# A change to a kernel

A Trainium2 kernel in raw Bass. Each change is traced through the code before it is run; then its result is given, and at the end why.

## The inputs

From the reference program:

~~~python
kernel_name = 'mk_conv_preact_d2_conv_nchw768_r2_e7c208'
~~~

The reference program's inputs, by name, type and shape:

~~~text
x: float32 [16, 384, 32, 32]
L0_conv_offset: float32 [48, 2]
~~~

## The kernel

This version passes the check below. Parts that the changes do not touch are left out, as marked.

~~~python
import numpy as np
import concourse.bass as bass
from concourse import mybir
from contextlib import ExitStack
FP32 = mybir.dt.float32
FP16 = mybir.dt.float16
INT32 = mybir.dt.int32
ALU = mybir.AluOpType
ACT = mybir.ActivationFunctionType
AX = mybir.AxisListType
BATCH, CHANNELS, HEIGHT, WIDTH = 16, 384, 32, 32
PIXELS = HEIGHT * WIDTH
OFFSETS = 48
BIND = CHANNELS // OFFSETS
PX_SCALE = 64.0
CT = CHANNELS // 128
GROUP = CHANNELS // 32
EPS = 1e-5
TARGET = 512
ROUND = 12582912.0
FAR = 31.5
HALF_SCALE = 256.0
RING = 12
EXTRA = BATCH - RING
PARTS = [(4, 2), (6, 2), (8, 4), (12, 4)] + [(j, 1) for j in range(EXTRA)]
KEPT = 4
EARLY_AT = 8
TURNS = 10
EARLY_FLIP = 10
DEEP = 3
WIDE = 5
EARLY = 2
FAST = 9
TAPS_X, TAPS_Y = WIDTH, 6
MORE_LINKS = 33
CHUNKS = 8
SUM_PAIRS = [(a, b) for a in range(CT) for b in range(CT) if abs(a - b) <= 1]
BY_TILE = (0, BATCH - 2, BATCH - 1)
G_IOTA, G_DX, G_DY, G_NEAR = 0, 48, 83, 92
G_ROW = G_NEAR + 44
G_COL = G_ROW + CHUNKS
G_SPAN = G_COL + 1
G_INSIDE = G_SPAN + WIDTH + 2
G_EYE = G_INSIDE + WIDTH + 2
G_SUM = G_EYE + 128
G_HAD = G_SUM + 128 * len(SUM_PAIRS)
G_LANE = G_HAD + 128
G_END = G_LANE + 1
G_OWN, G_ALL = G_END, G_END + CT * OFFSETS
SPLIT = (1, 2)
HELD = {1: 4, 2: 3}
PLUS, MINUS, PLUS_TWO, MINUS_TWO = range(4)
def geometry_constants():
    g = np.zeros((128, G_ALL), np.float32)
    p = np.arange(128)
    yi, xi = p // WIDTH, p % WIDTH
    g[:, G_IOTA:G_IOTA + OFFSETS] = np.arange(OFFSETS)
    g[:, G_DX:G_DX + 32] = xi[:, None] - np.arange(32)[None]
    g[:, G_DX + 32:G_DX + 35] = [-1, 0, 1]
    g[:, G_DY:G_DY + 6] = yi[:, None] - np.arange(6)[None] + 1
    g[:, G_DY + 6:G_DY + 9] = [-1, 0, 1]
    g[:, G_NEAR:G_NEAR + 44] = np.abs(g[:, G_DX:G_DX + 44]) <= 1
    g[:, G_ROW:G_ROW + CHUNKS] = 4 * np.arange(CHUNKS)[None] + yi[:, None]
    g[:, G_COL] = xi
    g[:, G_SPAN:G_INSIDE] = np.arange(-1, WIDTH + 1)
    g[:, G_INSIDE + 1:G_INSIDE + 1 + WIDTH] = 1
    g[:, G_EYE:G_EYE + 128] = np.eye(128)
    for n, (a, b) in enumerate(SUM_PAIRS):
        g[:, G_SUM + 128 * n:G_SUM + 128 * (n + 1)] = (128 * b + p[:, None]) // GROUP == (128 * a + p[None]) // GROUP
    g[:, G_HAD:G_HAD + 128] = hadamard()
    own = (128 * np.arange(CT)[None, :, None] + p[:, None, None]) // BIND == np.arange(OFFSETS)[None, None]
    g[:, G_OWN:G_OWN + CT * OFFSETS] = own.reshape(128, -1)
    g[:, G_LANE] = p % BIND
    return g
def hadamard():
    h = np.array([[1.0]], np.float32)
    while h.shape[0] < 128:
        h = np.block([[h, h], [h, -h]])
    return h
def hadamard_constants():
    h = hadamard() / HALF_SCALE
    return np.concatenate([h, -h, 2 * h, -2 * h], axis=1).astype(np.float16)
def place_of(i):
    return (i - EXTRA) % RING
def blocks_in(u):
    return (FAST - u + WIDE - 1) // WIDE
def build(nc, x_pad, offset, geo, had, out):
    ds = bass.ds
    x1_rows = nc.dram_tensor("x1_rows", [CHANNELS, BATCH * PIXELS], FP32).ap()
    stat_rows = nc.dram_tensor("stat_rows", [CHANNELS, BATCH * 2], FP32).ap()
    gn_rows = nc.dram_tensor("gn_rows", [CHANNELS, BATCH * 2], FP32).ap()
    x_bcp = x_pad[:, PIXELS:PIXELS + CHANNELS * PIXELS].rearrange("b (t c n) -> b c t n", t=CT, c=128)
    out_v = out.rearrange("b (t c) h w -> b c t (h w)", t=CT)
    ctx = ExitStack()
    with ctx:
        def sb(name, shape, dt=FP32):
            return ctx.enter_context(nc.sbuf_tensor(name, shape, dt))
        def sem(name):
            return ctx.enter_context(nc.semaphore(name))
        ring = sb("ring", [128, CT, RING, PIXELS])
        blk = sb("blk", [128, 2 * DEEP, PIXELS])
        other_a = sb("other_a", [128, PIXELS])
        parts = sb("parts", [128, 6, 2, PIXELS], FP16)
        geo_sb = sb("geo_sb", [128, G_END])
        had_sb = sb("had_sb", [128, 4, 128], FP16)
        first_w = sb("first_w", [128, 2, 128])
        beta = sb("beta", [128, BATCH])
        off_sb = sb("off_sb", [128, 2 * OFFSETS])
        rank = sb("rank", [128, OFFSETS])
        scrap = sb("scrap", [128, 4])
        count_f = sb("count_f", [128, 1])
        count_i = sb("count_i", [128, 1], INT32)
        sel = sb("sel", [128, FAST, 5])
        norm = sb("norm", [128, FAST, 2])
        view = sb("view", [128, FAST, CHUNKS + 1])
        place = sb("place", [128, FAST, 3], INT32)
        row_f = sb("row_f", [128, 2, CT])
        row_at = sb("row_at", [128, len(PARTS), CT], INT32)
        halfstat = sb("halfstat", [128, 4, CT - 1, 2, 6])
        pivot = sb("pivot", [128, BATCH])
        sums = sb("sums", [128, 2, BATCH])
        stat = sb("stat", [128, CT, BATCH, 2])
        gn = sb("gn", [128, CT, BATCH, 2])
        tmp = sb("tmp", [128, 3, CT, BATCH])
        moment = sb("moment", [128, CT, 2, BATCH])
        blk_gn = sb("blk_gn", [128, FAST, 2])
        blk_half = sb("blk_half", [128, WIDE, 2, 6])
        blk_stat = sb("blk_stat", [128, FAST, 2])
        early = parts[:, :, :, :].rearrange("p a b c -> p (a b c)").bitcast(FP32)
        wide = early[:, 0:OFFSETS * OFFSETS]
        flip = early[:, 0:2 * PIXELS].rearrange("p (u j c) -> p u j c", u=2, c=128)
        conv_w = early[:, OFFSETS * OFFSETS:OFFSETS * OFFSETS + FAST * TAPS_Y * TAPS_X]\
            .rearrange("p (k y x) -> p k y x", k=FAST, y=TAPS_Y)
        spare = OFFSETS * OFFSETS + FAST * TAPS_Y * TAPS_X
        own = early[:, OFFSETS * OFFSETS:OFFSETS * OFFSETS + CT * OFFSETS]
        px = early[:, spare:spare + 5 * OFFSETS].rearrange("p (v f) -> p v f", v=5)
        spare += 5 * OFFSETS
        wk = early[:, spare:spare + 6 * OFFSETS].rearrange("p (v f) -> p v f", v=6)
        spare += 6 * OFFSETS
        taps = early[:, spare:spare + FAST * 44].rearrange("p (k d) -> p k d", k=FAST)
        spare += FAST * 44
        place_f = early[:, spare:spare + FAST * 3].rearrange("p (k d) -> p k d", k=FAST)
        axes = EARLY * 2
        in_view = wk.rearrange("p v f -> p (v f)")[:, 0:axes * (WIDTH + 2)].rearrange("p (k a c) -> p k a c", k=EARLY, a=2)
        product = wk.rearrange("p v f -> p (v f)")[:, axes * (WIDTH + 2):axes * (2 * WIDTH + 2)]\
            .rearrange("p (k a c) -> p k a c", k=EARLY, a=2)
        tap3 = wk.rearrange("p v f -> p (v f)")[:, axes * (2 * WIDTH + 2):axes * (2 * WIDTH + 5)]\
            .rearrange("p (k a c) -> p k a c", k=EARLY, a=2)
        share = early[:, 2 * PIXELS:2 * PIXELS + axes * WIDTH].rearrange("p (k a c) -> p k a c", k=EARLY, a=2)
        aside = [other_a[:, :], early[:, 5 * PIXELS:6 * PIXELS]]
        own_x = [blk[:, 0, :], blk[:, 1, :], blk[:, 2, :], *aside]
        ps = [ctx.enter_context(nc.psum_tensor(f"ps{n}", [128, 2, 512], FP32)) for n in range(4)]
# ... lines 153 to 158 left out
        place_done = sem("place_done")
# ... lines 160 to 167 left out
        x_in = [sem(f"x_in{u}") for u in range(WIDE)]
        shift_in = [sem(f"shift_in{u}") for u in range(DEEP)]
        gn_in = [sem(f"gn_in{k}") for k in range(FAST)]
        centred = sem("centred")
        slope_ready = sem("slope_ready")
        mean_share = sem("mean_share")
        partial_done = sem("partial_done")
        flipped = sem("flipped")
        flip_masked = sem("flip_masked")
        upper_masked = sem("upper_masked")
        convolved = sem("convolved")
        x1_done = sem("x1_done")
        blk_stat_done = sem("blk_stat_done")
        blk_out = [sem(f"blk_out{u}") for u in range(WIDE)]
        xn_done = [sem(f"xn_done{t}") for t in range(CT)]
        first_w_done = sem("first_w_done")
        high_done = {t: sem(f"high_done{t}") for t in SPLIT}
# ... lines 185 to 201 left out
        more_in = sem("more_in")
        more_centred = sem("more_centred")
        more_flipped = sem("more_flipped")
# ... lines 205 to 210 left out
        def bc(ap, shape):
            return ap.broadcast_to(shape)
        def scaled(n, t):
            return blk[:, 2 * (t - 1) + n % 2, :]
        spare_parts = blk[:, 4, :].bitcast(FP16).rearrange("p (a n) -> p a n", a=2)
        def part_of(n, t, part):
            if t == 1:
                return parts[:, n % HELD[1], part, :]
            if n % HELD[2] == 2:
                return spare_parts[:, part, :]
            return parts[:, HELD[1] + n % HELD[2], part, :]
        def low(eng, n, t):
            eng.wait_ge(high_done[t], n + 1)
            eng.tensor_tensor(part_of(n, t, 1), scaled(n, t), part_of(n, t, 0), ALU.subtract).then_inc(low_done[t], 1)
        def fast_blocks_out(eng):
            for u in range(WIDE):
                eng.wait_ge(blk_out[u], 16 * blocks_in(u))
        def gather_part(eng, n, limit, signal):
            first, count = PARTS[n]
            at = place_of(first + BATCH) if first < EXTRA else place_of(first)
            runs = x1_rows[0:limit, :].rearrange("c (g n) -> (c g) n", n=count * PIXELS)
            for t in range(CT):
                eng.indirect_dma_start(ring[:, t, at:at + count, :].rearrange("p b n -> p (b n)"), None,
                                       runs, bass.IndirectOffsetOnAxis(ap=row_at[:, n, t:t + 1], axis=0),
                                       bounds_check=limit * BATCH // count - 1, oob_is_err=False).then_inc(signal, 16)
        def fetch_gn(eng, k):
            at = eng.value_load(place[0:1, k, 0:1], min_val=0, max_val=CHANNELS - BIND)
            eng.dma_start(blk_gn[:, k, :], gn_rows[ds(at, BIND), :].rearrange("c (b k) -> b c k", k=2)).then_inc(gn_in[k], 16)
        @block.sync
        def _(sp):
            sp.dma_start(off_sb[:, :], bc(offset.rearrange("(a f) k -> a (f k)", a=1), [128, 2 * OFFSETS])).then_inc(const_in, 16)
            sp.dma_start(geo_sb[:, :], geo[:, 0:G_END]).then_inc(const_in, 16)
            sp.dma_start(own, geo[:, G_OWN:G_ALL]).then_inc(const_in, 16)
            sp.dma_start(had_sb[:, :, :], had.rearrange("p (s n) -> p s n", s=4)).then_inc(const_in, 16)
            def fetch_shifted(k):
                at = sp.value_load(place[0:1, k, 2:3], min_val=1, max_val=PIXELS * (CHANNELS - BIND + 2) - 1)
                if k >= DEEP:
                    sp.wait_ge(flipped, k - DEEP + 1)
                sp.dma_start(blk[:, DEEP + k % DEEP, :],
                             x_pad[:, ds(at, BIND * PIXELS)].rearrange("b (c n) -> b c n", c=BIND)).then_inc(shift_in[k % DEEP], 16)
            def fetch_plain(k):
                at = sp.value_load(place[0:1, k, 1:2], min_val=PIXELS, max_val=PIXELS * (CHANNELS - BIND + 1))
                if k >= WIDE:
                    sp.wait_ge(blk_stat_done, k - WIDE + 1)
                    sp.wait_ge(blk_out[k % WIDE], 16 * (k // WIDE))
                elif k >= DEEP:
                    sp.wait_ge(x1_done, k - DEEP + 1)
                sp.dma_start(own_x[k % WIDE],
                             x_pad[:, ds(at, BIND * PIXELS)].rearrange("b (c n) -> b c n", c=BIND)).then_inc(x_in[k % WIDE], 16)
            for i in range(BATCH):
                if i >= 4:
                    sp.wait_ge(load_done[i % 4], 16 * (i // 4))
                if i >= RING:
                    sp.wait_ge(stat_done, i - RING + 1)
                    sp.wait_ge(sum_stat_done, i - RING + 1)
                sp.dma_start(ring[:, :, place_of(i), :], x_bcp[i]).then_inc(load_done[i % 4], 16)
                if i == EARLY_AT:
                    sp.wait_ge(place_done, 1)
                    for k in range(EARLY):
                        fetch_shifted(k)
# ... lines 271 to 285 left out
            with sp.If(active > FAST):
                for u in range(WIDE):
                    sp.wait_ge(blk_out[u], 16 * blocks_in(u))
                sp.wait_ge(stat_put, 16 * FAST)
                with sp.Fori(FAST, OFFSETS) as k:
                    m = k - FAST
                    sp.wait_ge(more_placed, 1)
                    sp.sem_clear(more_placed)
                    c_at = sp.value_load(place[0:1, 0, 0:1], min_val=0, max_val=CHANNELS - BIND)
                    x_at = sp.value_load(place[0:1, 0, 1:2], min_val=PIXELS, max_val=PIXELS * (CHANNELS - BIND + 1))
                    s_at = sp.value_load(place[0:1, 0, 2:3], min_val=1, max_val=PIXELS * (CHANNELS - BIND + 2) - 1)
                    sp.dma_start(blk[:, 0, :], x_pad[:, ds(x_at, BIND * PIXELS)].rearrange("b (c n) -> b c n", c=BIND)).then_inc(more_in, 16)
                    sp.dma_start(blk[:, DEEP, :], x_pad[:, ds(s_at, BIND * PIXELS)].rearrange("b (c n) -> b c n", c=BIND)).then_inc(more_in, 16)
                    sp.dma_start(blk_gn[:, 0, :], gn_rows[ds(c_at, BIND), :].rearrange("c (b k) -> b c k", k=2)).then_inc(more_in, 16)
                    sp.wait_ge(more_ready, m + 1)
                    sp.dma_start(x1_rows[ds(k * BIND, BIND), :].rearrange("c (b n) -> b c n", b=BATCH), blk[:, 0, :]).then_inc(more_out, 16)
                    sp.dma_start(stat_rows[ds(c_at, BIND), :].rearrange("c (b k) -> b c k", k=2), blk_stat[:, 0, :]).then_inc(more_out, 16)
            sp.wait_ge(stat_put, 16 * FAST)
            with sp.If(active > FAST):
# ... lines 305 to 307 left out
            def stored(n):
                return 16 * sum(CT if i in BY_TILE else 1 for i in range(n % 2, n + 1, 2))
            def store(n):
                i = n + EXTRA
                if n >= 2:
                    sp.wait_ge(store_done[n % 2], stored(n - 2))
                if n in BY_TILE:
                    for t in (2, 0, 1):
                        sp.wait_ge(result_done[t], n + 1)
                        sp.dma_start(out_v[i % BATCH][:, t, :], ring[:, t, place_of(i), :]).then_inc(store_done[n % 2], 16)
                else:
                    for t in (2, 0, 1):
                        sp.wait_ge(result_done[t], n + 1)
                    sp.dma_start(out_v[i % BATCH], ring[:, :, place_of(i), :]).then_inc(store_done[n % 2], 16)
            def reload(j):
                sp.wait_ge(store_done[j % 2], stored(j))
                sp.dma_start(ring[:, :, j, :], x_bcp[j]).then_inc(reload_done[j], 16)
            for n in range(BATCH):
                if n in (1, EXTRA):
# ... lines 327 to 333 left out
        def _(pool):
            def leave(k, u):
                pool.wait_ge(x1_done, k + 1)
                pool.dma_start(x1_rows[BIND * k:BIND * (k + 1), :].rearrange("c (b n) -> b c n", b=BATCH), own_x[u]).then_inc(blk_out[u], 16)
            image = [128, HEIGHT, WIDTH]
            for k in range(EARLY):
# ... lines 340 to 343 left out
            pool.wait_ge(rank_done, 1)
            pool.wait_ge(place_done, 1)
            for k in range(FAST):
                leave(k, k % WIDE)
# ... lines 348 to 365 left out
        def _(act):
            act.wait_ge(exp_in, 1)
            act.activation(taps[:, :, :], taps[:, :, :], ACT.Exp, scale=-2.0).then_inc(exp_done, 1)
            for i in range(BATCH):
                act.wait_ge(load_done[i % 4], 16 * (i // 4 + 1))
                image = ring[:, CT - 1, place_of(i), :]
                if i >= 1:
                    act.wait_ge(sum_stat_done, i)
                act.activation(pivot[:, i:i + 1], image[:, 0:1], ACT.Copy)
                act.activation(aside[0], image, ACT.Identity,
                               bias=image[:, 0:1], scale=-1.0, accum_out=sums[:, 0, i:i + 1])
                act.activation(aside[1], image, ACT.Square,
                               bias=image[:, 0:1], scale=-1.0, accum_out=sums[:, 1, i:i + 1]).then_inc(sum_stat_done, 1)
                k = i - EARLY_FLIP
                if 0 <= k < EARLY:
                    act.wait_ge(conv_w_done, 1)
                    act.wait_ge(flipped, k + 1)
                    for j in range(CHUNKS):
                        last = act.activation(flip[:, k, j, :], ps[k][:, j // 4, 128 * (j % 4):128 * (j % 4 + 1)],
                                              ACT.Copy, scale=view[:, k, j:j + 1])
                    last.then_inc(flip_masked, 1)
            act.wait_ge(std_in, 1)
            act.activation(tmp[:, 1, :, :], tmp[:, 1, :, :], ACT.Sqrt).then_inc(std_done, 1)
            def centre(k, u):
                act.wait_ge(shift_in[u], 16 * (k // DEEP + 1))
                act.wait_ge(gn_in[k], 16)
                act.activation(blk[:, DEEP + u, :], blk[:, DEEP + u, :], ACT.Identity,
                               bias=blk_gn[:, k, 0:1], scale=1.0).then_inc(centred, 1)
            act.wait_ge(gn_done, 1)
            act.dma_start(stat_rows.rearrange("(t c) n -> c t n", t=CT), stat[:, :, :, :].rearrange("c t b k -> c t (b k)")).then_inc(stat_out, 16)
            act.wait_ge(gn_out, 16)
            fetch_gn(act, EARLY)
            def put_stat(k):
                at = act.value_load(place[0:1, k, 0:1], min_val=0, max_val=CHANNELS - BIND)
                act.wait_ge(blk_stat_done, k + 1)
                act.dma_start(stat_rows[ds(at, BIND), :].rearrange("c (b k) -> b c k", k=2), blk_stat[:, k, :]).then_inc(stat_put, 16)
            def mask_upper(k):
                act.wait_ge(flipped, k + 1)
                act.wait_ge(convolved, k - 1)
                for j in range(CHUNKS // 2):
                    last = act.activation(flip[:, k % 2, j, :], ps[k % 2][:, 0, 128 * j:128 * (j + 1)],
                                          ACT.Copy, scale=view[:, k, j:j + 1])
                last.then_inc(upper_masked, 1)
            for k in range(EARLY, FAST):
                centre(k, k % DEEP)
# ... lines 411 to 417 left out
            for k in range(FAST - DEEP - EARLY, FAST):
                put_stat(k)
            active = act.value_load(count_i[0:1, 0:1], min_val=0, max_val=OFFSETS)
            with act.If(active > FAST):
                with act.Fori(FAST, OFFSETS) as k:
                    m = k - FAST
                    act.wait_ge(more_exp_in, m + 1)
                    act.activation(taps[:, 0:1, :], taps[:, 0:1, :], ACT.Exp, scale=-2.0).then_inc(more_exp_done, 1)
                    act.wait_ge(more_in, 48 * m + 48)
                    act.activation(blk[:, DEEP, :], blk[:, DEEP, :], ACT.Identity,
                                   bias=blk_gn[:, 0, 0:1], scale=1.0).then_inc(more_centred, 1)
            act.wait_ge(std_in, 2)
            act.activation(tmp[:, 1, :, :], tmp[:, 1, :, :], ACT.Sqrt).then_inc(std_done, 1)
            act.wait_ge(gn_done, 2)
            def weigh_first(n):
                if n >= 2:
                    act.wait_ge(product_done[2], n - 1)
                act.activation(first_w[:, n % 2, :], geo_sb[:, G_HAD:G_HAD + 128], ACT.Copy,
                               scale=gn[:, 0, (n + EXTRA) % BATCH, 0:1]).then_inc(first_w_done, 1)
            def normalise(n, t):
                i = n + EXTRA
                if n >= 2:
                    act.wait_ge(low_done[t], n - 1)
                act.activation(scaled(n, t), ring[:, t, place_of(i), :], ACT.Identity,
                               bias=gn[:, t, i % BATCH, 1:2], scale=gn[:, t, i % BATCH, 0:1]).then_inc(xn_done[t], 1)
            def high(n, t):
                if n >= HELD[t]:
                    act.wait_ge(product_done[1 if t == 1 else 0], n - HELD[t] + 1)
                act.wait_ge(xn_done[t], n + 1)
                act.activation(part_of(n, t, 0), scaled(n, t), ACT.Copy).then_inc(high_done[t], 1)
            for n in range(BATCH):
                for part, (first, count) in enumerate(PARTS):
# ... lines 450 to 462 left out
        def _(pe):
            pe.wait_ge(const_in, 64)
            def group_sums(count, bank, values):
                pe.wait_ge(sum_in, count)
                for n, (a, b) in enumerate(SUM_PAIRS):
                    rhs = values(b)
                    width = rhs.shape[-1]
                    last = pe.matmul(ps[0][:, bank, width * a:width * (a + 1)],
                                     geo_sb[:, G_SUM + 128 * n:G_SUM + 128 * (n + 1)], rhs,
                                     start=(n == 0), stop=(n == len(SUM_PAIRS) - 1))
                last.then_inc(sum_done, 1)
            eye = geo_sb[:, G_EYE:G_EYE + 128]
            def transpose_block(pixels, shifted):
                for j in range(CHUNKS):
                    last = pe.transpose(pixels[:, j // 4, 128 * (j % 4):128 * (j % 4 + 1)],
                                        shifted[:, 128 * j:128 * (j + 1)], eye)
                return last
            def convolve_block(sums, pixels, weights):
                for bank in range(2):
                    for j in range(3 * bank, 3 * bank + 5):
                        lo = max(4 * j - 1, 16 * bank)
                        hi = min(4 * j + 5, 16 * bank + 16)
                        last = pe.matmul(sums[:, bank, 32 * (lo - 16 * bank):32 * (hi - 16 * bank)],
                                         pixels[:, j, :], weights[:, lo - (4 * j - 1):hi - (4 * j - 1), :],
                                         start=(j == 3 * bank), stop=(j == 3 * bank + 4), skip_group_check=True)
                return last
            def transposes(k):
                if k < EARLY:
                    pe.wait_ge(shift_in[k], 16)
                else:
                    pe.wait_ge(centred, k - EARLY + 1)
                if k >= 2:
                    pe.wait_ge(flip_masked, k - 1)
                if k >= 2 + EARLY:
                    pe.wait_ge(upper_masked, k - 1 - EARLY)
                transpose_block(ps[k % 2], blk[:, DEEP + k % DEEP, :]).then_inc(flipped, 1)
            def convolve(k):
                pe.wait_ge(flip_masked, k + 1)
                if k >= EARLY:
                    pe.wait_ge(upper_masked, k + 1 - EARLY)
                if 2 <= k < 2 + EARLY:
                    pe.wait_ge(partial_done, k - 1)
                elif k >= 2:
                    pe.wait_ge(x1_done, k - 1)
                convolve_block(ps[2 + k % 2], flip[:, k % 2], conv_w[:, k]).then_inc(convolved, 1)
            def turn_over(count):
                for _ in range(count):
                    pe.matmul(ps[1][:, 1, :], eye, geo_sb[:, G_SUM:G_SUM + 512], start=True, stop=True)
# ... lines 511 to 525 left out
            pe.wait_ge(rank_done, 1)
            active = pe.value_load(count_i[0:1, 0:1], min_val=0, max_val=OFFSETS)
            with pe.If(active > FAST):
                pe.wait_ge(x1_done, FAST)
                with pe.Fori(FAST, OFFSETS) as k:
                    m = k - FAST
                    pe.wait_ge(more_centred, m + 1)
                    transpose_block(ps[0], blk[:, DEEP, :]).then_inc(more_flipped, 1)
                    pe.wait_ge(more_masked, m + 1)
                    pe.wait_ge(more_conv_w, m + 1)
                    convolve_block(ps[2], flip[:, 1], conv_w[:, 0]).then_inc(more_convolved, 1)
            turn_over(TURNS)
            group_sums(3, 0, lambda b: moment[:, b, :, :].rearrange("p k b -> p (k b)"))
            pe.wait_ge(gn_done, 2)
            pe.matmul(ps[3][:, 1, 0:BATCH], geo_sb[:, G_HAD:G_HAD + 128], gn[:, 0, :, 1],
                      start=True, stop=True).then_inc(beta_in, 1)
            def split_product(n, t, sign, ends):
                for part in range(2):
                    for h in range(2):
                        last = pe.matmul(ps[n % 4][:, h, :], had_sb[:, sign, :], part_of(n, t, part)[:, 512 * h:512 * (h + 1)],
                                         start=False, stop=ends and part == 1, skip_group_check=True)
                return last
            def all_three(n):
                pe.wait_ge(first_w_done, n + 1)
                if n >= 4:
                    pe.wait_ge(result_done[1], n - 3)
                for h in range(2):
                    pe.matmul(ps[n % 4][:, h, :], first_w[:, n % 2, :], ring[:, 0, place_of(n + EXTRA), 512 * h:512 * (h + 1)],
                              start=True, stop=False, skip_group_check=True)
                pe.wait_ge(low_done[1], n + 1)
                split_product(n, 1, PLUS, False)
                pe.wait_ge(low_done[2], n + 1)
                split_product(n, 2, MINUS, True).then_inc(product_done[2], 1)
            def last_again(n):
                pe.wait_ge(result_done[2], n + 1)
                split_product(n, 2, PLUS_TWO, True).then_inc(product_done[0], 1)
            def middle_again(n):
                pe.wait_ge(result_done[0], n + 1)
                split_product(n, 1, MINUS_TWO, True).then_inc(product_done[1], 1)
# ... lines 565 to 572 left out
        def _(dve):
            links = [0]
            def link(ins):
                links[0] += 1
                ins.then_inc(dve_link, 1)
                dve.wait_ge(dve_link, links[0])
# ... lines 579 to 603 left out
            link(dve.tensor_scalar(row_f[:, 1, :], row_f[:, 0, :], float(BIND), None, ALU.mult))
            dve.tensor_scalar(row_f[:, 0, :], row_f[:, 1, :], geo_sb[:, G_LANE:G_LANE + 1], None, ALU.add).then_inc(rank_done, 1)
            def slot_parameters(slot_ids, n, link, placed, exp_in, exp_done, exp_count, weighed):
                keep = slice(0, n)
# ... lines 608 to 611 left out
                link(dve.tensor_tensor(hit, bc(rank_v, shape), bc(slot_ids, shape), ALU.is_equal))
                for v in range(5):
                    link(dve.tensor_tensor(pick, hit, bc(px[:, v:v + 1, :], shape), ALU.mult))
                    link(dve.tensor_reduce(sel[:, keep, v], pick, AX.X, ALU.add))
                f, dx, dy = sel[:, keep, 0:1], sel[:, keep, 1:2], sel[:, keep, 2:3]
                link(dve.tensor_scalar(place_f[:, keep, 0:1], f, float(BIND), None, ALU.mult))
                link(dve.tensor_scalar(place_f[:, keep, 1:2], f, float(BIND * PIXELS), float(PIXELS), ALU.mult, ALU.add))
                link(dve.scalar_tensor_tensor(place_f[:, keep, 2:3], dy, -float(WIDTH), dx, ALU.mult, ALU.subtract))
                link(dve.tensor_scalar(place_f[:, keep, 2:3], place_f[:, keep, 2:3], 1.0 - PIXELS, PIXELS - 1.0, ALU.max, ALU.min))
                link(dve.tensor_tensor(place_f[:, keep, 2:3], place_f[:, keep, 2:3], place_f[:, keep, 1:2], ALU.add))
                dve.tensor_copy(place[:, keep, :], place_f[:, keep, :]).then_inc(placed, 1)
                link(dve.tensor_tensor(taps[:, keep, 0:35], bc(geo_sb[:, G_DX:G_DX + 35].rearrange("p (o d) -> p o d", o=1), [128, n, 35]),
                                       bc(sel[:, keep, 3:4], [128, n, 35]), ALU.add))
                link(dve.tensor_tensor(taps[:, keep, 35:44], bc(geo_sb[:, G_DY:G_DY + 9].rearrange("p (o d) -> p o d", o=1), [128, n, 9]),
                                       bc(sel[:, keep, 4:5], [128, n, 9]), ALU.add))
                dve.tensor_tensor(taps[:, keep, :], taps[:, keep, :], taps[:, keep, :], ALU.mult).then_inc(exp_in, 1)
                link(dve.tensor_tensor(view[:, keep, 0:CHUNKS], bc(geo_sb[:, G_ROW:G_ROW + CHUNKS].rearrange("p (o d) -> p o d", o=1), [128, n, CHUNKS]),
# ... lines 629 to 647 left out
            def slot_ids(k, n):
                return geo_sb[:, ds(G_IOTA + k, n)].rearrange("p (k o) -> p k o", o=1)
            slot_parameters(slot_ids(0, FAST), FAST, link, place_done, exp_in, exp_done, 1, conv_w_done)
            for n, (first, count) in enumerate(PARTS):
                last = dve.tensor_scalar(row_at[:, n, :], row_f[:, 0, :], float(BATCH // count), float(first // count), ALU.mult, ALU.add)
            last.then_inc(rows_ready, 1)
            def combine(i):
                dve.wait_ge(stat_done, i + 1)
                for t in range(CT - 1):
                    last = dve.bn_aggr(stat[:, t, i, :], halfstat[:, i % 4, t, :, :].rearrange("p h s -> p (h s)"))
                return last
            def early_shares():
                keep, shape = slice(0, EARLY), [128, EARLY, 2, WIDTH]
                wide_shape = [128, EARLY, 2, WIDTH + 2]
                def const(at):
                    return bc(geo_sb[:, at:at + WIDTH + 2].rearrange("p (k a c) -> p k a c", k=1, a=1), wide_shape)
                link(dve.tensor_tensor(in_view, const(G_SPAN), bc(sel[:, keep, 1:3].rearrange("p k (a o) -> p k a o", o=1), wide_shape), ALU.subtract))
                link(dve.tensor_scalar(in_view, in_view, 15.5, None, ALU.subtract))
                link(dve.tensor_tensor(in_view, in_view, in_view, ALU.mult))
                link(dve.tensor_scalar(in_view, in_view, 256.0, None, ALU.is_lt))
                dve.tensor_tensor(tap3[:, :, 0, :], taps[:, keep, 32:35], bc(norm[:, keep, 0:1], [128, EARLY, 3]), ALU.mult)
                dve.tensor_tensor(tap3[:, :, 1, :], taps[:, keep, 41:44], bc(norm[:, keep, 1:2], [128, EARLY, 3]), ALU.mult)
                link(dve.tensor_tensor(in_view, in_view, const(G_INSIDE), ALU.mult))
                for d in range(3):
                    link(dve.tensor_tensor(product if d else share, in_view[:, :, :, d:d + WIDTH], bc(tap3[:, :, :, d:d + 1], shape), ALU.mult))
                    if d:
                        link(dve.tensor_tensor(share, share, product, ALU.add))
            for i in range(BATCH):
                dve.wait_ge(load_done[i % 4], 16 * (i // 4 + 1))
                if i == EARLY_AT:
                    early_shares()
                for t in range(CT - 1):
                    for h in range(2):
                        last = dve.bn_stats(halfstat[:, i % 4, t, h, :], ring[:, t, place_of(i), 512 * h:512 * (h + 1)])
                last.then_inc(stat_done, 1)
                if i >= 1:
                    combine(i - 1)
            link(combine(BATCH - 1))
            dve.wait_ge(sum_stat_done, BATCH)
            deviation, second_moment = tmp[:, 1, 0, :], tmp[:, 2, 0, :]
# ... lines 688 to 694 left out
            def centre_moments():
                link(dve.tensor_tensor(first_moment, mean, group_mean, ALU.subtract))
                link(dve.tensor_tensor(second_moment, first_moment, first_moment, ALU.mult))
                dve.tensor_tensor(second_moment, second_moment, var, ALU.add).then_inc(sum_in, 1)
            dve.memset(scrap[:, 0:1], 0.0).then_inc(sum_in, 1)
            dve.wait_ge(sum_done, 1)
# ... lines 701 to 703 left out
            dve.wait_ge(sum_done, 2)
            dve.tensor_scalar(variance, by_tile[1], 1.0 / GROUP, EPS, ALU.mult, ALU.add).then_inc(std_in, 1)
            dve.tensor_scalar(gn[:, :, :, 0], group_mean, -1.0, None, ALU.mult)
            dve.wait_ge(std_done, 1)
            link(dve.reciprocal(gn[:, :, :, 1], variance))
            dve.memset(scrap[:, 1:2], 0.0).then_inc(gn_done, 1)
            def mask_pixels(pixels, shifted, k, first):
                return dve.tensor_tensor(pixels[:, first:CHUNKS, :], shifted[:, :, :].rearrange("p a (j c) -> p (a j) c", c=128)[:, first:CHUNKS, :],
                                         bc(view[:, k, first:CHUNKS].rearrange("p (j o) -> p j o", o=1), [128, CHUNKS - first, 128]), ALU.mult)
            def add_displaced(x1, sums, rstd):
                return dve.scalar_tensor_tensor(x1, sums[:, :, :].rearrange("p a n -> p (a n)"), rstd, x1, ALU.mult, ALU.add)
            def mask_block(k):
                dve.wait_ge(flipped, k + 1)
                if k >= 2:
                    dve.wait_ge(convolved, k - 1)
                mask_pixels(flip[:, k % 2], ps[k % 2], k, CHUNKS // 2).then_inc(flip_masked, 1)
            def partial(k):
                u = k % WIDE
                dve.wait_ge(convolved, k + 1)
                dve.wait_ge(x_in[u], 16 * (k // WIDE + 1))
                return add_displaced(own_x[u], ps[2 + k % 2], blk_gn[:, k, 1:2])
            def finish(k):
                u = k % WIDE
                dve.wait_ge(x1_done, k + 1)
                for h in range(2):
                    last = dve.bn_stats(blk_half[:, u, h, :], own_x[u][:, 512 * h:512 * (h + 1)])
                link(last)
                dve.bn_aggr(blk_stat[:, k, :], blk_half[:, u, :, :].rearrange("p h s -> p (h s)")).then_inc(blk_stat_done, 1)
            for k in range(EARLY):
                dve.wait_ge(gn_in[k], 16)
# ... lines 734 to 737 left out
            for k in range(EARLY):
                dve.wait_ge(mean_share, k + 1)
                dve.wait_ge(partial_done, k + 1)
                dve.tensor_tensor(blk[:, k, :], blk[:, k, :], aside[k], ALU.add).then_inc(x1_done, 1)
                finish(k)
                if k == 0:
# ... lines 744 to 750 left out
            with dve.If(active > FAST):
# ... lines 752 to 755 left out
                with dve.Fori(FAST, OFFSETS) as k:
                    m = k - FAST
                    step = [0]
                    def more(ins):
                        step[0] += 1
                        ins.then_inc(more_link, 1)
                        dve.wait_ge(more_link, MORE_LINKS * m + step[0])
                    slot_parameters(slot_ids(k, 1), 1, more, more_placed, more_exp_in, more_exp_done, m + 1, more_conv_w)
                    dve.wait_ge(more_flipped, m + 1)
                    mask_pixels(flip[:, 1], ps[0], 0, 0).then_inc(more_masked, 1)
                    dve.wait_ge(more_convolved, m + 1)
                    more(add_displaced(blk[:, 0, :], ps[2], blk_gn[:, 0, 1:2]))
# ... lines 768 to 770 left out
                    dve.memset(scrap[:, 2:3], 0.0)
                    dve.bn_aggr(blk_stat[:, 0, :], blk_half[:, 0, :, :].rearrange("p h s -> p (h s)")).then_inc(more_ready, 1)
                    dve.wait_ge(more_out, 32 * m + 32)
                    dve.memset(scrap[:, 3:4], 0.0)
# ... lines 775 to 782 left out
            link(dve.tensor_tensor(square, shift, shift, ALU.mult))
            dve.tensor_tensor(variance, variance, square, ALU.subtract).then_inc(std_in, 1)
            link(dve.tensor_tensor(group_mean, group_mean, shift, ALU.add))
            dve.wait_ge(std_done, 2)
# ... lines 787 to 793 left out
            def result(n, m):
                i = n + EXTRA
                dve.wait_ge(product_done[m], n + 1)
                dve.scalar_tensor_tensor(ring[:, m, place_of(i), :], ps[n % 4][:, :, :].rearrange("p a n -> p (a n)"),
                                         beta[:, i % BATCH:i % BATCH + 1], ring[:, m, place_of(i), :],
                                         ALU.add, ALU.add).then_inc(result_done[m], 1)
            for t in SPLIT:
                low(dve, 0, t)
# ... lines 802 to 810 left out
                if n >= 2:
                    result(n - 2, 1)
def kernel(x, L0_conv_offset):
    import concourse.bacc as bacc
    from concourse.bass_utils import run_bass_kernel_spmd
    x = np.ascontiguousarray(x)
    x_pad = np.zeros((BATCH, (CHANNELS + 2) * PIXELS), x.dtype)
    x_pad[:, PIXELS:PIXELS * (CHANNELS + 1)] = x.reshape(BATCH, -1)
    arrays = {"x_pad": x_pad, "offset": np.ascontiguousarray(L0_conv_offset),
              "geo": geometry_constants(), "had": hadamard_constants()}
    nc = bacc.Bacc("TRN2", target_bir_lowering=False, num_devices=1)
    args = [nc.dram_tensor(name, a.shape, mybir.dt.from_np(a.dtype), kind="ExternalInput").ap() for name, a in arrays.items()]
    out = nc.dram_tensor("out", (BATCH, CHANNELS, HEIGHT, WIDTH), FP32, kind="ExternalOutput").ap()
    build(nc, *args, out)
# ... lines 825 to 827 left out
~~~

## The check

Each version is built for the chip and then run in the instruction-level simulator with its race detector on. The run must end, and the outputs must be finite and agree with the reference within bounds. A version can fail by a data race, a semaphore race, a deadlock, NaN or inf, wrong values, a read of memory that it has not written, or a refusal by the build. The simulator fills memory that was never written with NaN and refuses most reads of bytes that still belong to an earlier tile.

## Change 1, to the kernel above

~~~diff
--- before.py
+++ after.py
@@ -13,6 +13,8 @@
 OFFSETS = 48
 BIND = CHANNELS // OFFSETS
 PX_SCALE = 64.0
+GRAIN = 64
+PITCH = PIXELS + GRAIN
 CT = CHANNELS // 128
 GROUP = CHANNELS // 32
 EPS = 1e-5
@@ -32,7 +34,7 @@
 EARLY = 2
 FAST = 9
 TAPS_X, TAPS_Y = WIDTH, 6
-MORE_LINKS = 33
+MORE_LINKS = 37
 CHUNKS = 8
 SUM_PAIRS = [(a, b) for a in range(CT) for b in range(CT) if abs(a - b) <= 1]
 BY_TILE = (0, BATCH - 2, BATCH - 1)
@@ -89,7 +91,7 @@
     x1_rows = nc.dram_tensor("x1_rows", [CHANNELS, BATCH * PIXELS], FP32).ap()
     stat_rows = nc.dram_tensor("stat_rows", [CHANNELS, BATCH * 2], FP32).ap()
     gn_rows = nc.dram_tensor("gn_rows", [CHANNELS, BATCH * 2], FP32).ap()
-    x_bcp = x_pad[:, PIXELS:PIXELS + CHANNELS * PIXELS].rearrange("b (t c n) -> b c t n", t=CT, c=128)
+    x_bcp = x_pad[:, PITCH:PITCH + CHANNELS * PITCH].rearrange("b (t c n) -> b c t n", t=CT, c=128)[:, :, :, 0:PIXELS]
     out_v = out.rearrange("b (t c) h w -> b c t (h w)", t=CT)
     ctx = ExitStack()
     with ctx:
@@ -98,14 +100,15 @@
         def sem(name):
             return ctx.enter_context(nc.semaphore(name))
         ring = sb("ring", [128, CT, RING, PIXELS])
-        blk = sb("blk", [128, 2 * DEEP, PIXELS])
+        blk_room = sb("blk_room", [128, DEEP * (PIXELS + PITCH)])
+        blk = blk_room[:, 0:2 * DEEP * PIXELS].rearrange("p (u n) -> p u n", n=PIXELS)
+        shifted = blk_room[:, DEEP * PIXELS:].rearrange("p (u n) -> p u n", n=PITCH)
         other_a = sb("other_a", [128, PIXELS])
         parts = sb("parts", [128, 6, 2, PIXELS], FP16)
         geo_sb = sb("geo_sb", [128, G_END])
         had_sb = sb("had_sb", [128, 4, 128], FP16)
         first_w = sb("first_w", [128, 2, 128])
         beta = sb("beta", [128, BATCH])
-        off_sb = sb("off_sb", [128, 2 * OFFSETS])
         rank = sb("rank", [128, OFFSETS])
         scrap = sb("scrap", [128, 4])
         count_f = sb("count_f", [128, 1])
@@ -113,10 +116,10 @@
         sel = sb("sel", [128, FAST, 5])
         norm = sb("norm", [128, FAST, 2])
         view = sb("view", [128, FAST, CHUNKS + 1])
-        place = sb("place", [128, FAST, 3], INT32)
+        place = sb("place", [128, FAST, 4], INT32)
         row_f = sb("row_f", [128, 2, CT])
         row_at = sb("row_at", [128, len(PARTS), CT], INT32)
-        halfstat = sb("halfstat", [128, 4, CT - 1, 2, 6])
+        halfstat = sb("halfstat", [128, 2, CT - 1, 2, 6])
         pivot = sb("pivot", [128, BATCH])
         sums = sb("sums", [128, 2, BATCH])
         stat = sb("stat", [128, CT, BATCH, 2])
@@ -137,9 +140,10 @@
         spare += 5 * OFFSETS
         wk = early[:, spare:spare + 6 * OFFSETS].rearrange("p (v f) -> p v f", v=6)
         spare += 6 * OFFSETS
+        off_sb = early[:, spare:spare + 2 * OFFSETS]
         taps = early[:, spare:spare + FAST * 44].rearrange("p (k d) -> p k d", k=FAST)
         spare += FAST * 44
-        place_f = early[:, spare:spare + FAST * 3].rearrange("p (k d) -> p k d", k=FAST)
+        place_f = early[:, spare:spare + FAST * 4].rearrange("p (k d) -> p k d", k=FAST)
         axes = EARLY * 2
         in_view = wk.rearrange("p v f -> p (v f)")[:, 0:axes * (WIDTH + 2)].rearrange("p (k a c) -> p k a c", k=EARLY, a=2)
         product = wk.rearrange("p v f -> p (v f)")[:, axes * (WIDTH + 2):axes * (2 * WIDTH + 2)]\
@@ -243,20 +247,20 @@
             sp.dma_start(own, geo[:, G_OWN:G_ALL]).then_inc(const_in, 16)
             sp.dma_start(had_sb[:, :, :], had.rearrange("p (s n) -> p s n", s=4)).then_inc(const_in, 16)
             def fetch_shifted(k):
-                at = sp.value_load(place[0:1, k, 2:3], min_val=1, max_val=PIXELS * (CHANNELS - BIND + 2) - 1)
+                at = sp.value_load(place[0:1, k, 2:3], min_val=GRAIN, max_val=PITCH * (CHANNELS - BIND + 1) + PIXELS - GRAIN)
                 if k >= DEEP:
                     sp.wait_ge(flipped, k - DEEP + 1)
-                sp.dma_start(blk[:, DEEP + k % DEEP, :],
-                             x_pad[:, ds(at, BIND * PIXELS)].rearrange("b (c n) -> b c n", c=BIND)).then_inc(shift_in[k % DEEP], 16)
+                sp.dma_start(shifted[:, k % DEEP, :],
+                             x_pad[:, ds(at, BIND * PITCH)].rearrange("b (c n) -> b c n", c=BIND)).then_inc(shift_in[k % DEEP], 16)
             def fetch_plain(k):
-                at = sp.value_load(place[0:1, k, 1:2], min_val=PIXELS, max_val=PIXELS * (CHANNELS - BIND + 1))
+                at = sp.value_load(place[0:1, k, 1:2], min_val=PITCH, max_val=PITCH * (CHANNELS - BIND + 1))
                 if k >= WIDE:
                     sp.wait_ge(blk_stat_done, k - WIDE + 1)
                     sp.wait_ge(blk_out[k % WIDE], 16 * (k // WIDE))
                 elif k >= DEEP:
                     sp.wait_ge(x1_done, k - DEEP + 1)
                 sp.dma_start(own_x[k % WIDE],
-                             x_pad[:, ds(at, BIND * PIXELS)].rearrange("b (c n) -> b c n", c=BIND)).then_inc(x_in[k % WIDE], 16)
+                             x_pad[:, ds(at, BIND * PITCH)].rearrange("b (c n) -> b c n", c=BIND)[:, :, 0:PIXELS]).then_inc(x_in[k % WIDE], 16)
             for i in range(BATCH):
                 if i >= 4:
                     sp.wait_ge(load_done[i % 4], 16 * (i // 4))
@@ -292,10 +296,10 @@
                     sp.wait_ge(more_placed, 1)
                     sp.sem_clear(more_placed)
                     c_at = sp.value_load(place[0:1, 0, 0:1], min_val=0, max_val=CHANNELS - BIND)
-                    x_at = sp.value_load(place[0:1, 0, 1:2], min_val=PIXELS, max_val=PIXELS * (CHANNELS - BIND + 1))
-                    s_at = sp.value_load(place[0:1, 0, 2:3], min_val=1, max_val=PIXELS * (CHANNELS - BIND + 2) - 1)
-                    sp.dma_start(blk[:, 0, :], x_pad[:, ds(x_at, BIND * PIXELS)].rearrange("b (c n) -> b c n", c=BIND)).then_inc(more_in, 16)
-                    sp.dma_start(blk[:, DEEP, :], x_pad[:, ds(s_at, BIND * PIXELS)].rearrange("b (c n) -> b c n", c=BIND)).then_inc(more_in, 16)
+                    x_at = sp.value_load(place[0:1, 0, 1:2], min_val=PITCH, max_val=PITCH * (CHANNELS - BIND + 1))
+                    s_at = sp.value_load(place[0:1, 0, 2:3], min_val=GRAIN, max_val=PITCH * (CHANNELS - BIND + 1) + PIXELS - GRAIN)
+                    sp.dma_start(blk[:, 0, :], x_pad[:, ds(x_at, BIND * PITCH)].rearrange("b (c n) -> b c n", c=BIND)[:, :, 0:PIXELS]).then_inc(more_in, 16)
+                    sp.dma_start(shifted[:, 0, :], x_pad[:, ds(s_at, BIND * PITCH)].rearrange("b (c n) -> b c n", c=BIND)).then_inc(more_in, 16)
                     sp.dma_start(blk_gn[:, 0, :], gn_rows[ds(c_at, BIND), :].rearrange("c (b k) -> b c k", k=2)).then_inc(more_in, 16)
                     sp.wait_ge(more_ready, m + 1)
                     sp.dma_start(x1_rows[ds(k * BIND, BIND), :].rearrange("c (b n) -> b c n", b=BATCH), blk[:, 0, :]).then_inc(more_out, 16)
@@ -389,7 +393,8 @@
             def centre(k, u):
                 act.wait_ge(shift_in[u], 16 * (k // DEEP + 1))
                 act.wait_ge(gn_in[k], 16)
-                act.activation(blk[:, DEEP + u, :], blk[:, DEEP + u, :], ACT.Identity,
+                skip = act.value_load(place[0:1, k, 3:4], min_val=0, max_val=GRAIN - 1)
+                act.activation(shifted[:, u, 0:PIXELS], shifted[:, u, ds(skip, PIXELS)], ACT.Identity,
                                bias=blk_gn[:, k, 0:1], scale=1.0).then_inc(centred, 1)
             act.wait_ge(gn_done, 1)
             act.dma_start(stat_rows.rearrange("(t c) n -> c t n", t=CT), stat[:, :, :, :].rearrange("c t b k -> c t (b k)")).then_inc(stat_out, 16)
@@ -424,7 +429,8 @@
                     act.wait_ge(more_exp_in, m + 1)
                     act.activation(taps[:, 0:1, :], taps[:, 0:1, :], ACT.Exp, scale=-2.0).then_inc(more_exp_done, 1)
                     act.wait_ge(more_in, 48 * m + 48)
-                    act.activation(blk[:, DEEP, :], blk[:, DEEP, :], ACT.Identity,
+                    skip = act.value_load(place[0:1, 0, 3:4], min_val=0, max_val=GRAIN - 1)
+                    act.activation(shifted[:, 0, 0:PIXELS], shifted[:, 0, ds(skip, PIXELS)], ACT.Identity,
                                    bias=blk_gn[:, 0, 0:1], scale=1.0).then_inc(more_centred, 1)
             act.wait_ge(std_in, 2)
             act.activation(tmp[:, 1, :, :], tmp[:, 1, :, :], ACT.Sqrt).then_inc(std_done, 1)
@@ -472,10 +478,10 @@
                                      start=(n == 0), stop=(n == len(SUM_PAIRS) - 1))
                 last.then_inc(sum_done, 1)
             eye = geo_sb[:, G_EYE:G_EYE + 128]
-            def transpose_block(pixels, shifted):
+            def transpose_block(pixels, tile, skip=0):
                 for j in range(CHUNKS):
                     last = pe.transpose(pixels[:, j // 4, 128 * (j % 4):128 * (j % 4 + 1)],
-                                        shifted[:, 128 * j:128 * (j + 1)], eye)
+                                        tile[:, ds(skip + 128 * j, 128)], eye)
                 return last
             def convolve_block(sums, pixels, weights):
                 for bank in range(2):
@@ -495,7 +501,8 @@
                     pe.wait_ge(flip_masked, k - 1)
                 if k >= 2 + EARLY:
                     pe.wait_ge(upper_masked, k - 1 - EARLY)
-                transpose_block(ps[k % 2], blk[:, DEEP + k % DEEP, :]).then_inc(flipped, 1)
+                skip = pe.value_load(place[0:1, k, 3:4], min_val=0, max_val=GRAIN - 1) if k < EARLY else 0
+                transpose_block(ps[k % 2], shifted[:, k % DEEP, :], skip).then_inc(flipped, 1)
             def convolve(k):
                 pe.wait_ge(flip_masked, k + 1)
                 if k >= EARLY:
@@ -530,7 +537,7 @@
                 with pe.Fori(FAST, OFFSETS) as k:
                     m = k - FAST
                     pe.wait_ge(more_centred, m + 1)
-                    transpose_block(ps[0], blk[:, DEEP, :]).then_inc(more_flipped, 1)
+                    transpose_block(ps[0], shifted[:, 0, :]).then_inc(more_flipped, 1)
                     pe.wait_ge(more_masked, m + 1)
                     pe.wait_ge(more_conv_w, m + 1)
                     convolve_block(ps[2], flip[:, 1], conv_w[:, 0]).then_inc(more_convolved, 1)
@@ -615,10 +622,14 @@
                     link(dve.tensor_reduce(sel[:, keep, v], pick, AX.X, ALU.add))
                 f, dx, dy = sel[:, keep, 0:1], sel[:, keep, 1:2], sel[:, keep, 2:3]
                 link(dve.tensor_scalar(place_f[:, keep, 0:1], f, float(BIND), None, ALU.mult))
-                link(dve.tensor_scalar(place_f[:, keep, 1:2], f, float(BIND * PIXELS), float(PIXELS), ALU.mult, ALU.add))
+                link(dve.tensor_scalar(place_f[:, keep, 1:2], f, float(BIND * PITCH), float(PITCH), ALU.mult, ALU.add))
                 link(dve.scalar_tensor_tensor(place_f[:, keep, 2:3], dy, -float(WIDTH), dx, ALU.mult, ALU.subtract))
                 link(dve.tensor_scalar(place_f[:, keep, 2:3], place_f[:, keep, 2:3], 1.0 - PIXELS, PIXELS - 1.0, ALU.max, ALU.min))
-                link(dve.tensor_tensor(place_f[:, keep, 2:3], place_f[:, keep, 2:3], place_f[:, keep, 1:2], ALU.add))
+                link(dve.tensor_tensor(place_f[:, keep, 3:4], place_f[:, keep, 2:3], place_f[:, keep, 1:2], ALU.add))
+                link(dve.tensor_scalar(place_f[:, keep, 2:3], place_f[:, keep, 3:4], 1.0 / GRAIN, 0.5 / GRAIN - 0.5, ALU.mult, ALU.add))
+                link(dve.tensor_scalar(place_f[:, keep, 2:3], place_f[:, keep, 2:3], ROUND, None, ALU.add))
+                link(dve.tensor_scalar(place_f[:, keep, 2:3], place_f[:, keep, 2:3], ROUND, float(GRAIN), ALU.subtract, ALU.mult))
+                link(dve.tensor_tensor(place_f[:, keep, 3:4], place_f[:, keep, 3:4], place_f[:, keep, 2:3], ALU.subtract))
                 dve.tensor_copy(place[:, keep, :], place_f[:, keep, :]).then_inc(placed, 1)
                 link(dve.tensor_tensor(taps[:, keep, 0:35], bc(geo_sb[:, G_DX:G_DX + 35].rearrange("p (o d) -> p o d", o=1), [128, n, 35]),
                                        bc(sel[:, keep, 3:4], [128, n, 35]), ALU.add))
@@ -654,7 +665,7 @@
             def combine(i):
                 dve.wait_ge(stat_done, i + 1)
                 for t in range(CT - 1):
-                    last = dve.bn_aggr(stat[:, t, i, :], halfstat[:, i % 4, t, :, :].rearrange("p h s -> p (h s)"))
+                    last = dve.bn_aggr(stat[:, t, i, :], halfstat[:, i % 2, t, :, :].rearrange("p h s -> p (h s)"))
                 return last
             def early_shares():
                 keep, shape = slice(0, EARLY), [128, EARLY, 2, WIDTH]
@@ -678,7 +689,7 @@
                     early_shares()
                 for t in range(CT - 1):
                     for h in range(2):
-                        last = dve.bn_stats(halfstat[:, i % 4, t, h, :], ring[:, t, place_of(i), 512 * h:512 * (h + 1)])
+                        last = dve.bn_stats(halfstat[:, i % 2, t, h, :], ring[:, t, place_of(i), 512 * h:512 * (h + 1)])
                 last.then_inc(stat_done, 1)
                 if i >= 1:
                     combine(i - 1)
@@ -814,8 +825,9 @@
     import concourse.bacc as bacc
     from concourse.bass_utils import run_bass_kernel_spmd
     x = np.ascontiguousarray(x)
-    x_pad = np.zeros((BATCH, (CHANNELS + 2) * PIXELS), x.dtype)
-    x_pad[:, PIXELS:PIXELS * (CHANNELS + 1)] = x.reshape(BATCH, -1)
+    x_pad = np.zeros((BATCH, CHANNELS + 2, PITCH), x.dtype)
+    x_pad[:, 1:CHANNELS + 1, 0:PIXELS] = x.reshape(BATCH, CHANNELS, PIXELS)
+    x_pad = x_pad.reshape(BATCH, -1)
     arrays = {"x_pad": x_pad, "offset": np.ascontiguousarray(L0_conv_offset),
               "geo": geometry_constants(), "had": hadamard_constants()}
     nc = bacc.Bacc("TRN2", target_bir_lowering=False, num_devices=1)
~~~

### Trace

1. Hunks in order.
- Constants: GRAIN 64, PITCH 1088, MORE_LINKS 33 to 37.
- `x_bcp` takes pitch 1088 and keeps 1024.
- `blk` becomes a view of `blk_room`, and `shifted` is a second view. The `off_sb` tensor goes.
- `place` gets 4 columns, `halfstat` 2 slots.
- `off_sb` moves into `early`, on `taps`. `place_f` gets 4 columns.
- `fetch_shifted`, `fetch_plain` and the long loop's DMAs get new bounds and shapes.
- `centre` and the long loop's ACT read at `ds(skip, PIXELS)`.
- PE transposes read `shifted`, with `skip` for k < 2.
- `slot_parameters` gets new place arithmetic.
- `halfstat` indices become `i % 2`. The host pads x per channel.

2. Space, in bytes per partition.
- ring 147456, blk_room 6336*4 = 25344, other_a 4096, parts 24576: 201472.
- geo_sb 1366*4 = 5464, had_sb 1024, first_w 1024, beta 64, rank 192: 209240.
- scrap 16, counts 8, sel 180, norm 72, view 324, place 144, row_f 24, row_at 96: 210104.
- halfstat 192, pivot 64, sums 128, stat 384, gn 384, tmp 576, moment 384, blk_gn 72, blk_half 240, blk_stat 72: 212600.

The Trainium skill's SBUF page leaves about 208 KiB. Rounding each tensor to 32 bytes adds 232, giving 212832. It fits narrowly, and the halved `halfstat` accounts for 192 of the saving.

3. Views. `blk` covers floats 0..6143. `shifted` slots are 3072..4159, 4160..5247 and 5248..6335, ending exactly at 6336. Do they overlap live data? `own_x` uses blk slots 0..2, below 3072. `scaled` reaches blk 3 and `spare_parts` is blk 4 (4096..5119), both first written after `gn_done` 2, when the transposes are finished. The overlap is dead by then.

4. Layout of `early` (6144 floats): wide to 2304, conv_w to 4032, px to 4272, wk to 4560, taps to 4956, place_f now to 4992. ACT writes `aside[1]` at 5120..6143 from its first image, so the wider place_f stays clear. `off_sb` is 4560..4655, the head of taps. Its DMA signals `const_in`. Its readers are among left-out DVE lines before `rank_done`; the printed part of `slot_parameters` reads px and sel, and writes taps only after many links. Whether left-out lines use that region as scratch cannot be seen, but nothing printed does.

5. Place arithmetic. s = 1088(8f+1), d in [-1023, 1023], so at = s+d. Is the floor to 64 exact? At r = 0 the sum is q - 0.4921875, rounding to q; at r = 63 it is q + 0.4921875, also q. q stays near 6400 with fractions of 1/128, under 2^24 steps, so fp32 holds it. ROUND is added in a separate instruction, then `(v - ROUND) * 64`. Smallest: f = 0, d = -1023 gives 65, base 64, skip 1. Largest: 1088*377 + 1023 gives base 1088*377 + 960, skip 63. These equal min_val GRAIN and the stated max_val. The end, 385*1088 + 960, is below 386*1088. Each new step is linked, and the final copy to int32 covers four columns that are all written.

6. Link count. One link is removed and five come in (add, scale, round, unround, subtract): plus 4, and 33 + 4 = 37. `MORE_LINKS * m + step[0]` stays in step on the second trip.

7. DMA shapes. Shifted: source [16, 8, 1088] to 128 partitions of 1088. Plain: [16, 8, 1024] to 1024. `x_bcp[i]` is [128, 3, 1024]. The host array is (386*1088) per batch, with channels from row 1, matching s. Every tail float of `shifted` is written by its DMA, and pads are zeros, so no NaN enters. skip + 1024 is at most 1087, inside 1088. A displaced row may now pick pad zeros where it picked a neighbour channel before; those pixels are outside the image and belong to the view mask, whose computation is partly left out (slot_parameters). In-image pixels have the same values.

8. `centre` writes 0..1023 and reads skip..skip+1023 of the same slot. Does the overlap lose data? The source lies ahead of the destination. The hazard the skill describes belongs to VectorE's 2-port modes; this is ScalarE, at one element per cycle, ascending. Element i is written after i + skip has been read. A start held in a register is element aligned.

9. Who orders the reads of `place[.., 3]`? PE for k = 0, 1: DVE copy, `place_done`, SP wait, DMA, `shift_in[k]`, PE wait, value_load. Its transposes end at 63 + 1024 = 1087, in bounds. ACT for k = 2..8: after `gn_done`, and `fetch_gn` reads place there as well. Long loop: `more_placed`, SP, DMA, `more_in` 48m+48, ACT. DVE rewrites place only after `more_out` 32m+32, which follows `more_ready`, `more_convolved` and `more_centred`; that activation needed the loaded register. Ordered on every trip.

10. Slot reuse in `shifted`: k = 3 reuses slot 0 after `flipped` 1, k = 5 slot 2 after `flipped` 3. `centre`'s tail read precedes `centred`, hence `flipped`. The long loop's slot 0 write follows the `blk_out` totals, reached through `x1_done` of every fast block. Closed.

11. `halfstat`, two slots. Trip 5: bn_stats writes slot 1, then `combine(4)` waits `stat_done` 5 and reads slot 0. Trip 6 writes slot 0. Is that write ordered after `combine(4)`'s read? Only a `load_done` wait stands between them. With four slots, the next write of slot 0 was in trip 8, after `combine(6)` had waited `stat_done` 7, an increment queued behind `combine(4)`. So the semaphore cover is gone. What remains is a write after a read on one engine. The skill calls VectorE's queue strict FIFO and says the next operation, unless it is not held, does not start until the pipe drains; its warning is for a read after a write. Trip 6's bn_stats also streams 512 elements before its result, while bn_aggr reads 12. The read-after-write direction keeps its wait: `combine(i)` waits for `stat_done` i+1. Write against write is covered too: trip 6 comes after the wait for `stat_done` 5. The values are right; a detector that wants a semaphore for same-engine write-after-read would object.

12. Names: `mask_pixels` has a parameter `shifted`, which shadows the view and receives a PSUM tile. `transpose_block` now uses `tile`. fp32 transposes at a register-held offset read SBUF, which PE can read.

13. Weighing. Arithmetic, bounds, links, aliases and space close. The riskiest new access is trip i+1's bn_stats write over the slot `combine(i-1)` just read, closed by the in-order VectorE queue. Unseen `off_sb` readers and the narrow space leave smaller doubts. The forecast is a pass.

Verdict before the run: it passes the check (chance of passing: 77 in 100).

### Result

The version was refused by the build.

~~~text
AssertionError: a register-held lhsT / LDWEIGHTS address is not supported with float32 operands
  line 468, in build: @block.tensor
  line 520, in _: transposes(k)
  line 505, in transposes: transpose_block(ps[k % 2], shifted[:, k % DEEP, :], skip).then_inc(flipped, 1)
  line 483, in transpose_block: last = pe.transpose(pixels[:, j // 4, 128 * (j % 4):128 * (j % 4 + 1)],
~~~

## Trying a fix

The build refuses a float32 stationary operand whose address is in a register. Its trail runs from `transposes(k)` to `pe.transpose` in `transpose_block`. The transposed data is the stationary operand, since a transpose computes in.T @ identity. For k < EARLY the change loads `skip` from `place[0:1, k, 3:4]` and passes `tile[:, ds(skip + 128 * j, 128)]`, so blocks 0 and 1 get a register-held address. Later blocks are moved to offset 0 by `centre` and pass 0, as does the long loop. Swapping the operands would not transpose. A repair must move blocks 0 and 1 to offset 0 before PE reads them, and signal it. ACT can do this after image EARLY_AT, with the same overlapping move as `centre` but no bias, which keeps the aligned fetch.

~~~diff
--- before.py
+++ after.py
@@ -174,4 +174,5 @@
         gn_in = [sem(f"gn_in{k}") for k in range(FAST)]
         centred = sem("centred")
+        early_moved = sem("early_moved")
         slope_ready = sem("slope_ready")
         mean_share = sem("mean_share")
@@ -381,4 +382,9 @@
                 act.activation(aside[1], image, ACT.Square,
                                bias=image[:, 0:1], scale=-1.0, accum_out=sums[:, 1, i:i + 1]).then_inc(sum_stat_done, 1)
+                if i == EARLY_AT:
+                    for k in range(EARLY):
+                        act.wait_ge(shift_in[k], 16)
+                        skip = act.value_load(place[0:1, k, 3:4], min_val=0, max_val=GRAIN - 1)
+                        act.activation(shifted[:, k, 0:PIXELS], shifted[:, k, ds(skip, PIXELS)], ACT.Copy).then_inc(early_moved, 1)
                 k = i - EARLY_FLIP
                 if 0 <= k < EARLY:
@@ -479,8 +485,8 @@
                 last.then_inc(sum_done, 1)
             eye = geo_sb[:, G_EYE:G_EYE + 128]
-            def transpose_block(pixels, tile, skip=0):
+            def transpose_block(pixels, tile):
                 for j in range(CHUNKS):
                     last = pe.transpose(pixels[:, j // 4, 128 * (j % 4):128 * (j % 4 + 1)],
-                                        tile[:, ds(skip + 128 * j, 128)], eye)
+                                        tile[:, 128 * j:128 * (j + 1)], eye)
                 return last
             def convolve_block(sums, pixels, weights):
@@ -495,5 +501,5 @@
             def transposes(k):
                 if k < EARLY:
-                    pe.wait_ge(shift_in[k], 16)
+                    pe.wait_ge(early_moved, k + 1)
                 else:
                     pe.wait_ge(centred, k - EARLY + 1)
@@ -502,6 +508,5 @@
                 if k >= 2 + EARLY:
                     pe.wait_ge(upper_masked, k - 1 - EARLY)
-                skip = pe.value_load(place[0:1, k, 3:4], min_val=0, max_val=GRAIN - 1) if k < EARLY else 0
-                transpose_block(ps[k % 2], shifted[:, k % DEEP, :], skip).then_inc(flipped, 1)
+                transpose_block(ps[k % 2], shifted[:, k % DEEP, :]).then_inc(flipped, 1)
             def convolve(k):
                 pe.wait_ge(flip_masked, k + 1)
~~~

Every PE operand is now static. ACT's move follows `shift_in[k]`, PE follows `early_moved`, and slot reuse still follows `flipped`. The new wait needs only loads up to image 8 and `place_done`, so no cycle shows in the printed lines. No SBUF is added. Risks are faults the build had hidden: ACT's overlapping register-held read, the two `halfstat` slots, and left-out readers of `off_sb`. A pass is the likelier outcome. Chance of passing: 72 in 100.

The patched version failed with a data race.

~~~text
RaceCondition: Single-core race (core 0)
WRITE(halfstat) without proper synchronization with prior op READ(halfstat) which is DVE instruction #73, but this WRITE is only synchronized with DVE instructions through #68.
Prior Instruction I-2349 : DVE BNStatsAggregate wait:S[stat_done]>=1 out=[dt.float32@stat_set:[[96, 128], [1, 2]]] in=[dt.float32@halfstat_set:[[48, 128], [1, 12]]] 
Current Instruction I-2352 : DVE BNStats wait:S[load_done2]>=16 out=[dt.float32@halfstat_set:[[48, 128], [1, 6]]] in=[dt.float32@ring_set+10240:[[36864, 128], [1, 512]]] 
~~~

### A second try, on top of the first

The run shows the first fault gone: the build accepts the transposes, and the simulator now reports the race of trace step 11. BNStats I-2352, which waits for `load_done2`, is trip 2's write of `halfstat` slot 0. It follows BNStatsAggregate I-2349, instruction #73, the slot's reader in `combine(0)`. The last DVE count waited for is `stat_done` 1, which covers only up to #68, trip 0's final `bn_stats`. The change to `i % 2` removed the spacing that supplied this cover. Four slots need 192 more bytes, more than the space of step 2 leaves. Putting `combine(i - 1)` first in each trip suffices: in trip i it waits for `stat_done` i, raised by trip i-1's statistics, which are then queued behind `combine(i - 2)`. Trip i's writes to that slot come after the wait.

~~~diff
--- before.py
+++ after.py
@@ -690,4 +690,6 @@
                         link(dve.tensor_tensor(share, share, product, ALU.add))
             for i in range(BATCH):
+                if i >= 1:
+                    combine(i - 1)
                 dve.wait_ge(load_done[i % 4], 16 * (i // 4 + 1))
                 if i == EARLY_AT:
@@ -697,6 +699,4 @@
                         last = dve.bn_stats(halfstat[:, i % 2, t, h, :], ring[:, t, place_of(i), 512 * h:512 * (h + 1)])
                 last.then_inc(stat_done, 1)
-                if i >= 1:
-                    combine(i - 1)
             link(combine(BATCH - 1))
             dve.wait_ge(sum_stat_done, BATCH)
~~~

Each two-slot overwrite now follows a wait for an increment queued behind the slot's read. `combine` waits only for statistics already issued, so no cycle arises, and `combine(15)` stays after the loop with its link. Counts and SBUF are unchanged. What remains is later code the race had hidden: ACT's register-held overlapping move, the aliased views of `blk_room`, and wrong values from unseen lines. These looked ordered, so a pass is likely. Chance of passing: 77 in 100.

The patched version passed the check.

The run confirms that the build takes the fixed offsets and that two `halfstat` slots pass once `combine(i - 1)` leads each trip; the patched version was not run on a chip. Both faults are cured for the check. Given up: trip i's statistics no longer stand ahead of `combine(i - 1)`'s wait, and blocks 0 and 1 each need an extra ACT copy before PE. That copy could also follow image 9. The "must" of the first try is too strong: fetching blocks 0 and 1 from their exact address, as the kernel did before the change, would also give PE a fixed offset, but it would give up the aligned fetch for those blocks.

## Why change 1 failed

The builder takes a float32 stationary operand only at an address fixed at build time; the rule comes from its message. The Trainium skill's TensorE page makes a transpose's data input a matmul operand, and this build treats it as `lhsT`. Before the change, `shifted[:, 128 * j:128 * (j + 1)]` had constant bounds.

The second rule is the race detector's: a VectorE write over bytes that an earlier VectorE compute instruction read needs a wait that covers that read, such as a wait for an increment on the read itself or on a compute instruction queued behind it, or an explicit drain. Four slots, reused four trips apart, had supplied it.

On a chip. The build refuses this version, so no program exists and nothing reaches a chip.

The trace in hindsight. Step 12 went wrong: "fp32 transposes at a register-held offset read SBUF, which PE can read." It tested whether PE can reach the memory and never whether this operand of this dtype may take a register address. Step 9 followed the same `value_load` on PE and stopped at its ordering and the bound 1087. Three printed facts would have raised the question: the data input of `pe.transpose` is the stationary operand, `blk_room` is FP32 by the default of `sb`, and this was the only register-held offset in a printed PE operand.

Step 11 found the lost semaphore cover on `halfstat` and named the detector's objection, but then closed the point on queue order, and step 13 repeated that. The first patched run raised exactly that objection. Since the check includes the race detector, the point should have counted against the forecast. The patched version keeps two slots, so the space total of step 2 still holds: 212600 bytes plus 232 for rounding.

To carry over. When a change puts a register-held offset, such as a `value_load` result, into a TensorE operand, settle which operand is stationary and what its dtype is. A float32 `lhsT`, including the data input of a transpose, needs an address fixed at build time. When a change cuts the slots of a rotating buffer, recount which wait covers each slot's last read before the slot is written again, on the same engine too.
